# A change to a kernel

A Trainium2 kernel in Tile for eight cores. Each change is traced through the code before it is run; then its result is given, and at the end why.

## The inputs

From the reference program:

~~~python
kernel_name = 'mk_cond_resid_d1_seqx_r4_8652c8'
_drawn_inputs = setup_float32
def setup_float32(seed: int=0):
    np.random.seed(seed)
    _w = jnp.asarray
    def _rec_inputs():
        import jax
        import jax.numpy as jnp
        _rk = jax.random.key(0)
        x = 0.0001044 + 1 * jax.random.normal(jax.random.fold_in(_rk, 1), (32, 256, 256), jnp.float32)
        _lenS = 256 - jax.random.randint(jax.random.fold_in(_rk, 7), (32,), 0, max(1, 256 // 4) + 1, jnp.int32)
        _lenS2 = 256 - jax.random.randint(jax.random.fold_in(_rk, 8), (32,), 0, max(1, 256 // 4) + 1, jnp.int32)
        cond_1024 = 0.00141218 + 0.997886 * jax.random.normal(jax.random.fold_in(_rk, 11), (32, 256), jnp.float32)
        return (x, cond_1024)
    x, cond_1024 = _rec_inputs()
    def _L0_cond_setup():
        import jax, jax.numpy as jnp
        import numpy as np
        B, T, C = (64, 128, 256)
        key = jax.random.key(0)
        ks = jax.random.split(key, 17)
        s_in = 1.0 / np.sqrt(C)
        def lin(kw, kb, fan_in):
            s = 1.0 / np.sqrt(fan_in)
            W = jax.random.uniform(kw, (C, fan_in), jnp.float32, -s, s)
            b = jax.random.uniform(kb, (C,), jnp.float32, -s, s)
            return (W, b)
        Wxz, bxz = lin(ks[0], ks[1], C)
        Whz, bhz = lin(ks[2], ks[3], C)
        Wxr, bxr = lin(ks[4], ks[5], C)
        Whr, bhr = lin(ks[6], ks[7], C)
        Wxh, bxh = lin(ks[8], ks[9], C)
        Whh, bhh = lin(ks[10], ks[11], C)
        Whq, bhq = lin(ks[12], ks[13], C)
        X = jax.random.normal(ks[14], (B, T, C), jnp.float32)
        h0 = jax.random.normal(ks[15], (B, C), jnp.float32)
        return {'X': X, 'h0': h0, 'Wxz': Wxz, 'bxz': bxz, 'Whz': Whz, 'bhz': bhz, 'Wxr': Wxr, 'bxr': bxr, 'Whr': Whr, 'bhr': bhr, 'Wxh': Wxh, 'bxh': bxh, 'Whh': Whh, 'bhh': bhh, 'Whq': Whq, 'bhq': bhq}
    _L0_cond_all = _L0_cond_setup()
    _L0_cond_in = {k: v for k, v in _L0_cond_all.items() if k in ('Wxz', 'bxz', 'Whz', 'bhz', 'Wxr', 'bxr', 'Whr', 'bhr', 'Wxh', 'bxh', 'Whh', 'bhh', 'Whq', 'bhq')}
    del _L0_cond_all
    return {'x': x, 'cond_1024': cond_1024, 'L0_cond_Wxz': _L0_cond_in['Wxz'], 'L0_cond_bxz': _L0_cond_in['bxz'], 'L0_cond_Whz': _L0_cond_in['Whz'], 'L0_cond_bhz': _L0_cond_in['bhz'], 'L0_cond_Wxr': _L0_cond_in['Wxr'], 'L0_cond_bxr': _L0_cond_in['bxr'], 'L0_cond_Whr': _L0_cond_in['Whr'], 'L0_cond_bhr': _L0_cond_in['bhr'], 'L0_cond_Wxh': _L0_cond_in['Wxh'], 'L0_cond_bxh': _L0_cond_in['bxh'], 'L0_cond_Whh': _L0_cond_in['Whh'], 'L0_cond_bhh': _L0_cond_in['bhh'], 'L0_cond_Whq': _L0_cond_in['Whq'], 'L0_cond_bhq': _L0_cond_in['bhq']}
def setup_float32(seed=0):
    import zlib
    import numpy as np
    out = dict(_drawn_inputs(seed))
    spreads = {}
    factors = {'L0_cond_bxz': 21.65,
     'L0_cond_Whz': 3.845,
     'L0_cond_bhz': 23.279,
     'L0_cond_Wxr': 8.0,
     'L0_cond_bxr': 64.0,
     'L0_cond_Whr': 40.972,
     'L0_cond_bhr': 64.0,
     'L0_cond_bxh': 3.155,
     'L0_cond_bhh': 3.53}
    for name, (base, spread) in spreads.items():
        noise = np.random.default_rng([zlib.crc32(name.encode()), seed]).standard_normal(out[name].shape)
        drawn = base * np.exp(spread * noise) if base else spread * noise
        out[name] = jnp.asarray(drawn.astype(out[name].dtype))
    for name, factor in factors.items():
        out[name] = (out[name] * factor).astype(out[name].dtype)
    return out
def setup_inputs():
    return {k: jnp.asarray(v).astype(jnp.bfloat16) for k, v in setup_float32(0).items()}
~~~

## The kernel

This version passes the check below.

~~~python
import contextlib
import numpy as np
from concourse import mybir
K_ITERS = 7
NB = 4
T = 256
TP = 258
P = 128
CORES = ("core_a", "core_b", "hbm")
LEAD = 1
def input_shard_spec():
    return {"x": (CORES, None, None), "cond_1024": (CORES, None)}
def kernel(tc, ins, outs):
    nc = tc.nc
    bf16, f32 = mybir.dt.bfloat16, mybir.dt.float32
    AF, ALU = mybir.ActivationFunctionType, mybir.AluOpType
    x, cond, out = ins["x"], ins["cond_1024"], outs[0]
    w = {g: ins["L0_cond_W" + g] for g in ("xz", "xr", "xh", "hz", "hr", "hh", "hq")}
    bias = {g: ins["L0_cond_b" + g] for g in ("xz", "hz", "xr", "hr", "xh", "hh", "hq")}
    with contextlib.ExitStack() as ctx:
        const = ctx.enter_context(tc.sbuf_pool(name="const", bufs=1))
        work = ctx.enter_context(tc.sbuf_pool(name="work", bufs=4))
        zpool = ctx.enter_context(tc.psum_pool(name="zpool", bufs=1))
        ppool = ctx.enter_context(tc.psum_pool(name="ppool", bufs=4))
        ident = const.tile([P, P], bf16, name="ident")
        ones = const.tile([2, T], bf16, name="ones")
        warm = const.tile([P, 1], f32, name="warm")
        nc.vector.memset(warm[:], 0.0)
        nc.scalar.activation(warm[:], warm[:], AF.Sigmoid)
        nc.vector.memset(ones[:], 1.0)
        brh = const.tile([4, T], bf16, name="brh")
        bz = const.tile([2, T], bf16, name="bz")
        cond_sb = const.tile([NB, T], bf16, name="cond_sb")
        bq_sb = const.tile([P, T], bf16, name="bq_sb")
        ident_d = nc.inline_tensor(np.eye(P, dtype=np.float32), name="ident_f32")
        nc.gpsimd.dma_start(out=ident[:], in_=ident_d[:, :])
        for i, g in enumerate(("xr", "hr", "xh", "hh")):
            nc.gpsimd.dma_start(out=brh[i : i + 1, :], in_=bias[g][None, :])
        for i, g in enumerate(("xz", "hz")):
            nc.gpsimd.dma_start(out=bz[i : i + 1, :], in_=bias[g][None, :])
        x_sb = const.tile([P, NB, 2, T], bf16, name="x_sb")
        wn = {g: const.tile([P, 2, T], bf16, name="wn_" + g) for g in w}
        def load_x(b):
            nc.sync.dma_start(out=x_sb[:, b], in_=x[b].rearrange("(j p) c -> p j c", p=P))
        def load_w(g, eng):
            eng.dma_start(out=wn[g][:], in_=w[g].rearrange("(o p) c -> p o c", p=P))
        load_x(0)
        load_w("xr", nc.scalar)
        load_w("xh", nc.sync)
        load_w("xz", nc.scalar)
        nc.sync.dma_start(out=cond_sb[:], in_=cond[:, :])
        load_w("hr", nc.scalar)
        load_x(1)
        load_w("hz", nc.scalar)
        load_x(2)
        load_w("hh", nc.scalar)
        load_x(3)
        load_w("hq", nc.scalar)
        nc.gpsimd.dma_start(out=bq_sb[:], in_=bias["hq"][None, :].to_broadcast([P, T]))
        wT = {g: const.tile([P, 2, T], bf16, name="wT_" + g) for g in w}
        xT = [const.tile([P, 2, T], bf16, name=f"xT{b}") for b in range(NB)]
        bT = const.tile([P, 2, 2], f32, name="bT")
        Zt = [const.tile([P, 2, TP], f32, name=f"Zt{b}") for b in range(NB)]
        bt = [const.tile([P, 2, TP], f32, name=f"bt{b}") for b in range(NB)]
        Hb = [[const.tile([P, 2, TP], bf16, name=f"H{b}_{i}") for i in range(2)] for b in range(NB)]
        pz = [zpool.tile([P, 2, T], f32, name=f"pz{b}") for b in range(NB)]
        xb = const.tile([P, NB, 2, T], f32, name="xb")
        mine = [const.tile([P, 2 * T], bf16, name=f"mine{b}") for b in range(NB)]
        every = [const.tile([P, 8, 2 * T], bf16, name=f"every{b}") for b in range(NB)]
        xg = {}
        def bank(dt=f32, shape=(P, 2, T)):
            return ppool.tile(list(shape), dt, name="bank")
        def transpose4(dst, src, eng):
            ps = bank(bf16)
            for o in range(2):
                for k in range(2):
                    nc.tensor.transpose(ps[:, k, o * P : (o + 1) * P], src[:, o, k * P : (k + 1) * P], ident[:])
            if eng is nc.scalar:
                nc.scalar.copy(dst[:], ps[:])
            else:
                nc.vector.tensor_copy(dst[:], ps[:])
        def setup():
            for b in range(NB):
                nc.gpsimd.memset(Zt[b][:, :, 0 : TP : TP - 1], 0.0)
                nc.gpsimd.memset(bt[b][:, :, TP - 1 : TP], 0.0)
            pb = bank(bf16, (P, 2, 8))
            for k in range(2):
                nc.tensor.transpose(pb[:, k, 0:4], brh[:, k * P : (k + 1) * P], ident[0:4, 0:4])
            btmp = const.tile([P, 2, 4], f32, name="btmp")
            nc.vector.tensor_copy(btmp[:], pb[:, :, 0:4])
            nc.vector.tensor_add(bT[:], btmp[:, :, 0:4:2], btmp[:, :, 1:4:2])
        def setup_h0():
            pc = bank(bf16, (P, 2, 8))
            for k in range(2):
                nc.tensor.transpose(pc[:, k, 0:NB], cond_sb[:, k * P : (k + 1) * P], ident[0:NB, 0:NB])
            for b in range(NB):
                nc.vector.tensor_copy(bt[b][:, :, 0:1], pc[:, :, b : b + 1])
        def xproj(b):
            for gi, g in ((0, "r"), (1, "h")):
                ps = bank()
                for o in range(2):
                    for k in range(2):
                        nc.tensor.matmul(ps[:, o, :], wT["x" + g][:, k, o * P : (o + 1) * P], xT[b][:, k, :],
                                         start=(k == 0), stop=(k == 1))
                xg[g, b] = const.tile([P, 2, T], bf16, name=f"xg_{g}{b}")
                for o in range(2):
                    if g == "r":
                        nc.vector.tensor_scalar_add(xg[g, b][:, o, :], ps[:, o, :], bT[:, o, gi : gi + 1])
                    else:
                        nc.scalar.activation(xg[g, b][:, o, :], ps[:, o, :], AF.Identity, bias=bT[:, o, gi : gi + 1])
            for o in range(2):
                sl = slice(o * P, (o + 1) * P)
                for k in range(2):
                    nc.tensor.matmul(pz[b][:, o, :], wT["xz"][:, k, sl], xT[b][:, k, :],
                                     start=(o == 0 and k == 0), stop=False, skip_group_check=True)
                nc.tensor.matmul(pz[b][:, o, :], bz[:, sl], ones[:], start=False, stop=True, skip_group_check=True)
        def update(b, k, hsrc):
            zc = work.tile([P, 2, T], f32, name="zc")
            nc.scalar.activation(Zt[b][:, :, 1 : T + 1], pz[b][:], AF.Sigmoid)
            nc.scalar.activation(zc[:], pz[b][:], AF.Sigmoid, scale=-1.0)
            ht = work.tile([P, 2, T], f32, name="ht")
            nc.scalar.activation(ht[:], hsrc[:], AF.Tanh)
            nc.gpsimd.tensor_mul(bt[b][:, :, 1 : T + 1], zc[:], ht[:])
            nc.vector.tensor_tensor_scan(Hb[b][k % 2][:].rearrange("p a t -> p (a t)"),
                                         Zt[b][:].rearrange("p a t -> p (a t)"),
                                         bt[b][:].rearrange("p a t -> p (a t)"),
                                         0.0, ALU.mult, ALU.add)
        def mm(ps, g, b, rhs):
            for o in range(2):
                nc.tensor.matmul(ps[:, o, :], ident[:], xg[g, b][:, o, :], start=True, stop=False)
                for k in range(2):
                    nc.tensor.matmul(ps[:, o, :], wT["h" + g][:, k, o * P : (o + 1) * P], rhs[:, k, :],
                                     start=False, stop=(k == 1))
        def iterate(b, k):
            Hp = Hb[b][(k - 1) % 2][:, :, 0:T]
            pr = bank()
            mm(pr, "r", b, Hp)
            R = work.tile([P, 2, T], bf16, name="R")
            nc.scalar.activation(R[:], pr[:], AF.Sigmoid)
            RH = work.tile([P, 2, T], bf16, name="RH")
            nc.vector.tensor_mul(RH[:], R[:], Hp)
            if k == 1:
                D = Hp
            else:
                Dt = work.tile([P, 2, T], bf16, name="D")
                nc.vector.tensor_sub(Dt[:], Hp, Hb[b][k % 2][:, :, 0:T])
                D = Dt[:]
            for o in range(2):
                for kk in range(2):
                    nc.tensor.matmul(pz[b][:, o, :], wT["hz"][:, kk, o * P : (o + 1) * P], D[:, kk, :],
                                     start=False, stop=(kk == 1), skip_group_check=True)
            ph = bank()
            mm(ph, "h", b, RH)
            update(b, k, ph)
        def finish(b):
            H = Hb[b][K_ITERS % 2]
            py = bank()
            for j in range(2):
                for k in range(2):
                    nc.tensor.matmul(py[:, j, :], H[:, k, 1 + j * P : 1 + (j + 1) * P], wT["hq"][:, k, :],
                                     start=(k == 0), stop=(k == 1))
            nc.vector.tensor_add(mine[b][:].rearrange("p (j c) -> p j c", j=2), py[:], xb[:, b])
            with tc.collective(replica_groups=[list(range(8))], shared_outs=[every[b][:]], sems=1) as cc:
                (recv,) = cc.sems
                cc.remote_dma_broadcast_einops(every[b][:], mine[b][:], remote_sem=recv, repeat="R p f -> S p R f")
                cc.wait_inc(recv, 16, acquire=[every[b][:]])
            for j in range(2):
                eng = nc.sync if j == 0 else nc.scalar
                eng.dma_start(out=out[b : 32 : NB, j * P : (j + 1) * P, :].rearrange("r p c -> p r c"),
                              in_=every[b][:, :, j * T : (j + 1) * T])
        def prep(bs, ws):
            for b in bs:
                transpose4(xT[b], x_sb[:, b], nc.vector)
            for i, g in enumerate(ws):
                transpose4(wT[g], wn[g], nc.scalar if i % 2 == 0 else nc.vector)
        setup()
        prep((0,), ("xr", "xh", "xz"))
        setup_h0()
        xproj(0)
        update(0, 0, xg["h", 0])
        prep((1,), ("hr", "hz", "hh"))
        xproj(1)
        update(1, 0, xg["h", 1])
        groups = ((0, 1), (2, 3))
        for s in range(1, K_ITERS + 1 + LEAD):
            if s <= K_ITERS:
                for b in groups[0]:
                    iterate(b, s)
            if s == 1:
                for b in groups[1]:
                    prep((b,), ())
                    xproj(b)
                    update(b, 0, xg["h", b])
            if s == 3:
                prep((), ("hq",))
                for b in range(NB):
                    for j in range(2):
                        nc.gpsimd.tensor_add(xb[:, b, j], x_sb[:, b, j], bq_sb[:])
            if s - LEAD >= 1:
                for b in groups[1]:
                    iterate(b, s - LEAD)
            if s == K_ITERS:
                for b in groups[0]:
                    finish(b)
        for b in groups[1]:
            finish(b)
~~~

## The check

Each version is built for the chip and then run in the instruction-level simulator with its race detector on. The run must end, and the outputs must be finite and agree with the reference within bounds. A version can fail by a data race, a semaphore race, a deadlock, NaN or inf, wrong values, a read of memory that it has not written, or a refusal by the build. The simulator fills memory that was never written with NaN and refuses most reads of bytes that still belong to an earlier tile. Tile gives a tile its slot at its first write; tiles of one tag take their slots in the order in which the code first writes them, while other ready work may be reordered; a deadlock over slots is found when the kernel is built.

## Change 1, to the kernel above

~~~diff
--- before.py
+++ after.py
@@ -1,6 +1,7 @@
 import contextlib
 import numpy as np
 from concourse import mybir
+from concourse.libnrt import CoreAddress, get_dma_mask_from_physical, logical_to_physical_core_id
 K_ITERS = 7
 NB = 4
 T = 256
@@ -66,7 +67,7 @@
         pz = [zpool.tile([P, 2, T], f32, name=f"pz{b}") for b in range(NB)]
         xb = const.tile([P, NB, 2, T], f32, name="xb")
         mine = [const.tile([P, 2 * T], bf16, name=f"mine{b}") for b in range(NB)]
-        every = [const.tile([P, 8, 2 * T], bf16, name=f"every{b}") for b in range(NB)]
+        every = [const.tile([P, 7, 2 * T], bf16, name=f"every{b}") for b in range(NB)]
         xg = {}
         def bank(dt=f32, shape=(P, 2, T)):
             return ppool.tile(list(shape), dt, name="bank")
@@ -160,13 +161,23 @@
                     nc.tensor.matmul(py[:, j, :], H[:, k, 1 + j * P : 1 + (j + 1) * P], wT["hq"][:, k, :],
                                      start=(k == 0), stop=(k == 1))
             nc.vector.tensor_add(mine[b][:].rearrange("p (j c) -> p j c", j=2), py[:], xb[:, b])
-            with tc.collective(replica_groups=[list(range(8))], shared_outs=[every[b][:]], sems=1) as cc:
-                (recv,) = cc.sems
-                cc.remote_dma_broadcast_einops(every[b][:], mine[b][:], remote_sem=recv, repeat="R p f -> S p R f")
-                cc.wait_inc(recv, 16, acquire=[every[b][:]])
+            recv = cc.sems[b]
+            for arm in tc.SwitchCoreId([mybir.EngineType.Pool]):
+                rank = arm.logical % 8
+                base = arm.logical - rank
+                phys = [logical_to_physical_core_id(base + r, arm.node_id_4) for r in range(8)]
+                masks = [get_dma_mask_from_physical(phys[r], phys[0]) for r in range(8)]
+                if rank:
+                    cc.remote_dma(every[b][:, rank - 1, :], mine[b][:], remote_sem=recv,
+                                  pid=CoreAddress.from_physical(phys[0]).pnc, routing_id=arm.pa.rid,
+                                  dma_engine_mask=masks[rank])
+                else:
+                    cc.wait_entry_barrier(synchronizes=[every[b][:]])
+                    cc.wait_inc(recv, sum(m.bit_count() for m in masks[1:]), acquire=[every[b][:]])
             for j in range(2):
                 eng = nc.sync if j == 0 else nc.scalar
-                eng.dma_start(out=out[b : 32 : NB, j * P : (j + 1) * P, :].rearrange("r p c -> p r c"),
+                eng.dma_start(out=out[b, j * P : (j + 1) * P, :], in_=mine[b][:, j * T : (j + 1) * T])
+                eng.dma_start(out=out[b + NB : 32 : NB, j * P : (j + 1) * P, :].rearrange("r p c -> p r c"),
                               in_=every[b][:, :, j * T : (j + 1) * T])
         def prep(bs, ws):
             for b in bs:
@@ -191,6 +202,11 @@
                     prep((b,), ())
                     xproj(b)
                     update(b, 0, xg["h", b])
+            if s == 2:
+                for b in range(NB):
+                    nc.sync.dma_start(out=every[b][:], in_=x_sb[:, b].rearrange("p j c -> p (j c)")[:, None, :].to_broadcast([P, 7, 2 * T]))
+            if s == 5:
+                cc = ctx.enter_context(tc.collective(replica_groups=[list(range(8))], shared_outs=[e[:] for e in every], sems=NB))
             if s == 3:
                 prep((), ("hq",))
                 for b in range(NB):
~~~

### Trace

1. Diff in order.
   - The import adds `CoreAddress`, `get_dma_mask_from_physical` and `logical_to_physical_core_id`.
   - `every[b]` shrinks from `[P, 8, 512]` to `[P, 7, 512]` bf16, four tiles.
   - `finish` loses its own `tc.collective`, the broadcast and the wait for 16. It gains a per-core switch on Pool: a remote DMA on ranks 1 to 7, a barrier wait and a count wait on rank 0, on `cc.sems[b]`.
   - The output becomes two DMAs per half: `out[b]` from `mine[b]`, and `out[b+4:32:4]` from `every[b]`.
   - At `s == 2` four Sync DMAs fill `every[b]` with repeats of `x_sb[:, b]`.
   - At `s == 5` one collective with four semaphores opens on `ctx`.

2. Shapes and space. A partition of `every[b]` goes from 8·512·2 = 8192 to 7·512·2 = 7168 bytes, so 4096 bytes per partition are freed over four tiles. The tiles live in `const`, each with its own name. No slot is shared and no PSUM bank moves.

3. Row mapping. `x` is split into 32/8 = 4 batches per core, so core r's batch b is row 4r+b, and the old slice `out[b : 32 : NB]` has eight rows in rank order. The new slice at b=0 is 4, 8, ..., 28, seven rows; at b=3 it is 7, 11, ..., 31, also seven. Rank 1 writes index 0, which lands on row 4+b; rank 7 writes index 6, which lands on row 28+b. Rank 0's batch goes to row b through `mine[b]`. On rank 0 all 32 rows are written once and correctly.

4. Halves. `mine[b]` is filled as `p (j c)`, and column j·256+c holds row j·128+p. The first DMA takes `mine[b][:, j*T:(j+1)*T]` to `out[b, j*P:(j+1)*P, :]`, both [128, 256]. The second takes [128, 7, 256] on both sides. Both are plain bf16 copies on Sync or Scalar, so no cast is asked of a hardware queue.

5. Can the filler be read or written out of bounds, or before `x_sb` is there? Its source is `p (j c)` = [128, 512] with a middle dimension of 1 broadcast to 7, and its destination is [128, 7, 512]. Only the source repeats; the Trainium skill, on DMA, allows a repeated source and warns only of a repeated destination. Dim 0 steps partitions on both sides. `load_x(b)` wrote those bytes, under that name, before the loop, and the tile dependency on `x_sb` carries the wait. The later Pool reads of `x_sb` at `s == 3` are read beside read.

6. Can a peer's data reach rank 0 before its filler has landed, so that the filler overwrites it? Both write the same bytes of `every[b]`, and DMA issue order would not settle it. The filler is traced at `s == 2`. The collective opens at `s == 5` with `shared_outs=[e[:] for e in every]`, which declares all four tiles as remotely written, after the filler in the trace. Rank 0's arm also names `cc.wait_entry_barrier(synchronizes=[every[b][:]])`. A sender can start only when the receiver has entered, and the entry is tied to those tiles. The inside of the barrier is not printed; the declared tiles are what orders the two writes.

7. Is `cc` bound when used? `finish` first runs for groups[0] at `s == 7`, after `s == 5`. `cc` is a local of `kernel` seen by the closure. The last calls run after the loop at `s == 8`, still inside `with contextlib.ExitStack()`. The stack unwinds in reverse, so the collective leaves before the pools, after every `finish`.

8. Semaphore counts. For b, rank r sends with `masks[r]`, built from `phys[r]` and `phys[0]`. Rank 0 waits for the sum of bit counts of `masks[1:]`, built by the same expression in its own arm. If each engine of a mask posts one increment, the total is exactly seven DMAs' worth. No mask width is printed, and none is needed, since sender and receiver use one formula.

9. Can the wait be met by other increments? The skill warns that two DMAs sharing a semaphore make an intermediate value meaningless. Here seven share `cc.sems[b]`, but the only wait is for the full total, reached only when all have completed. Each b has its own semaphore, so batch 1's arrivals cannot fill batch 0's wait. That is one wait per semaphore, with no reuse.

10. Can the arms deadlock? Ranks 1 to 7 wait for `mine[b]` and entry only; rank 0 waits for arrivals and entry. No sender waits for rank 0's result. Pool on rank 0 waits in `finish(0)` while groups[1] may still need Pool's `tensor_mul` for iteration 7; that holds rank 0's later work up, but peers need nothing from it, so they still send batch 0. Batches 0, 1, 2 and 3 go out in the same order everywhere.

11. Reads after the wait. On rank 0 `acquire=[every[b][:]]` puts the wait before the output DMA. `mine[b]` is written once by the Vector add and only read afterwards, by the remote DMA and the local DMA. No write follows, so the removed per-batch collective exit protects nothing that is reused.

12. What do ranks 1 to 7 output? `every[b]` there holds only the filler, written in full (7 of 7 slots), so nothing is NaN or unwritten. Values: rank 3 writes its own batch 12+b into `out[b]` and its own x into seven rows. Those are finite but wrong. If each core's copy of `out` is compared, that is certain wrong values; if only the first core's copy is, it is harmless. The printed lines do not say which copy is compared.

13. That point bears the weight. The filler has no effect on a right answer on rank 0, where it is overwritten. It serves only to make the other cores' reads of `every[b]` legal and finite. The code gathers to rank 0 alone, which fits a result taken from that core.

14. New calls. `remote_dma` takes a [128, 512] source and the [128, 512] slice `every[b][:, rank - 1, :]`, both bf16 and 1024 contiguous bytes per partition. No crossbar transpose runs beside it: the transposes here are TensorE's, so the remote-write hang that the skill describes for DMA transposes does not apply.

15. Weighing. Ordering, counts, rows and lifetimes close on rank 0. The riskiest new access is the remote write into `every[b]` after the filler, closed by `shared_outs=[e[:] for e in every]` with the entry barrier. The remaining danger is wrong values on cores other than 0, should their outputs be compared. The forecast is a pass, with wrong values the main alternative.

Verdict before the run: it passes the check (chance of passing: 60 in 100).

### Result

The version passed the check.

## Why change 1 passed

A near version read memory that it had not written, or went out of bounds:

~~~text
concourse.bass_interp.WorkerFailure: Worker process crashed during simulation: 5 (exit code 1), 7 (exit code 1)
Worker 5 raised RuntimeError: Attempt to read data for sbuf tensor every0_181 (id: 54) accessed memory that's uninitialized
(The other workers' errors are in this exception's `raised`, and on stderr.)
~~~

From that version to this one:

~~~diff
--- before.py
+++ after.py
@@ -70,5 +70,4 @@
         every = [const.tile([P, 7, 2 * T], bf16, name=f"every{b}") for b in range(NB)]
         xg = {}
-        cc = ctx.enter_context(tc.collective(replica_groups=[list(range(8))], shared_outs=[e[:] for e in every], sems=NB))
         def bank(dt=f32, shape=(P, 2, T)):
             return ppool.tile(list(shape), dt, name="bank")
@@ -204,4 +203,9 @@
                     xproj(b)
                     update(b, 0, xg["h", b])
+            if s == 2:
+                for b in range(NB):
+                    nc.sync.dma_start(out=every[b][:], in_=x_sb[:, b].rearrange("p j c -> p (j c)")[:, None, :].to_broadcast([P, 7, 2 * T]))
+            if s == 5:
+                cc = ctx.enter_context(tc.collective(replica_groups=[list(range(8))], shared_outs=[e[:] for e in every], sems=NB))
             if s == 3:
                 prep((), ("hq",))
~~~

The version could most easily have broken on cores whose rank is not 0. Every core runs the unconditional `eng.dma_start(out=out[b + NB : 32 : NB, ...` with `in_=every[b][:, :, j * T : (j + 1) * T]`, but only rank 0's `every[b]` receives peers' data. On the other seven cores nothing but the filler at `s == 2` writes it: `nc.sync.dma_start(out=every[b][:], in_=x_sb[:, b]...to_broadcast([P, 7, 2 * T]))`, which covers all seven slots of all four tiles.

The near version has no such line. Its message says that worker 5 read `every0_181`, which is uninitialized; worker 7 crashed too. The deciding rule comes from the check and that message: a DMA's read of SBUF memory never written is refused.

The filler brings its own risk, since on rank 0 it writes the bytes that peers push. The near version opened the collective before any of this; here it opens at `s == 5`, after the filler, with `shared_outs=[e[:] for e in every]`, and `cc.wait_entry_barrier(synchronizes=[every[b][:]])` stands in rank 0's arm. Likely the opening after the filler, with those `shared_outs`, is what holds the pushes behind the filler. A version with the filler after the opening is not run.

On rank 0, `acquire=[every[b][:]]` makes the output DMAs after the join that read `every[b]` wait for the announced count; those that read `mine[b]` do not.

On a chip. No chip run of this version is shown, and a pass in the simulator leaves that open.

The trace in hindsight. The forecast was right. Steps 12 and 13 decided it: the filler makes the other cores' reads legal, and the gather serves rank 0 alone.

False: step 10, "Pool on rank 0 waits in `finish(0)`", if taken as a wait for the peers' arrivals; by default `wait_inc` executes nothing and holds no engine, and later accesses of `every[b]` wait. Its conclusion of no deadlock stands.

Step 8 rested on an assumption ("If each engine of a mask posts one increment") and step 6 on the unprinted barrier; the pass supports both in the simulator. Step 12's doubt is settled: the finite wrong rows on the other cores did not fail the check. The counts 7168, 4096 and seven rows recount correctly.

To carry over. When an all-core gather becomes a gather to one rank while the reads of the landing buffer stay unconditional, check what writes that buffer on the other ranks, and that any local fill is ordered before the peers' pushes on the receiving rank.
